# A change to a kernel

A Trainium2 kernel in raw Bass. Each change is traced through the code before it is run; then its result is given, and at the end why.

## The inputs

The reference program's inputs, by name, type and shape:

~~~text
x: float32 [32, 256, 256]
ctx_1024: float32 [32, 256, 256]
L0_xattn_Wq: float32 [256, 256]
L0_xattn_Wk: float32 [256, 256]
L0_xattn_Wv: float32 [256, 256]
L1_xattn_norm1_w: float32 [256]
L1_xattn_norm1_b: float32 [256]
L1_xattn_norm2_w: float32 [256]
L1_xattn_norm2_b: float32 [256]
L1_xattn_norm3_w: float32 [256]
L1_xattn_norm3_b: float32 [256]
L1_xattn_gamma1: float32 [256]
L1_xattn_gamma2: float32 [256]
L1_xattn_fc1_w: float32 [4, 256]
L1_xattn_fc1_b: float32 [4]
L1_xattn_fc2_w: float32 [256, 4]
L1_xattn_fc2_b: float32 [256]
~~~

## The kernel

This version passes the check below. Parts that the changes do not touch are left out, as marked.

~~~python
from contextlib import ExitStack
import concourse.bass as bass
from concourse import mybir
F32 = mybir.dt.float32
BF16 = mybir.dt.bfloat16
I32 = mybir.dt.int32
ALU = mybir.AluOpType
ACT = mybir.ActivationFunctionType
AX = mybir.AxisListType
P = 128
B = 32
N = 256
D = 256
NT = N // P
DC = D // P
TILES = B * NT
NH = 16
DK = D // NH
H = 4
U = H + 2
EPS = 1e-5
VW = 32
SCALE1 = float(D) ** -0.5
RSQRT_SEED = float(0x5F3759DF)
NEWTON = 3
NCHAIN = 9 + 3 * NEWTON
SLOTS_L = ((0, 1, 3), (3, 1, 2), (5, 1, 1))
SLOTS_R = ((0, 3, 2), (1, 3, 2), (2, 1, 1))
QUADS = B // 4
SLOT = 64
SU = 6 * U
CO = 2 * H + 2
SC = 6 * CO
HP = [(8 * o + 2 * i + e, 8 * o + 2 * i + e + 2) for o in range(2) for e in range(2) for i in (0, 2)]
NHP = len(HP)
COLS = {}
# ... lines 37 to 41 left out
NPAR = _n
def build(nc, x, ctx, x0t, c0t, wqt, wkt, wvt, params, out):
    stack = ExitStack()
    def sb(name, shape, dt=F32):
        return stack.enter_context(nc.sbuf_tensor(name, shape, dt))
    def sem(name):
        return stack.enter_context(nc.semaphore(name))
    psum = stack.enter_context(nc.psum_tensor("psum", [P, 8 * 512], F32))
    bank = [psum[:, 512 * i:512 * (i + 1)] for i in range(8)]
    def tiles(ap, w=256):
        return ap[:, 0:2 * w].rearrange("p (a b) -> p a b", a=2)
    par = sb("par", [P, NPAR])
    ident = sb("ident", [P, P])
    identb = sb("identb", [P, P], BF16)
    sel = sb("sel", [2 * VW, NT * P], BF16)
    meanw = sb("meanw", [P, P])
    scalew = sb("scalew", [P, P])
# ... lines 59 to 61 left out
    kTm = sb("kTm", [P, 2, 2, N])
    v1 = sb("v1", [P, NT, NH, VW])
    hmax = sb("hmax", [P, 4, NT])
    hsum = sb("hsum", [P, NT, NH])
# ... lines 66 to 74 left out
    XT, FT = sb("XT", [P, 2, DC, N]), sb("FT", [P, 2, DC, N])
    Fall = sb("Fall", [P, B * DC * N])
    nmax = sb("nmax", [P, 2, NT])
    E = sb("E", [P, 2, NT * N])
    PT = sb("PT", [P, 2, NT * N])
    V1 = sb("V1", [P, 4, NT, H + 1])
    OA = sb("OA", [P, QUADS, NT, 4, H + 1])
    a5c = sb("a5c", [P, DC, H + 1])
    MT = sb("MT", [P, DC, U])
    prodQ = sb("prodQ", [P, DC, (H + 1) ** 2])
    prodK = sb("prodK", [P, DC, U * U])
    Q = sb("Q", [P, (H + 1) ** 2])
    K = sb("K", [P, U * U])
# ... lines 88 to 100 left out
    cutR = wkT[:, :, :].rearrange("p c d -> p (c d)")[:, 0:TILES * U].rearrange("p (t k) -> p t k", k=U)
    sU = sb("sU", [P, 2, TILES, SLOT], BF16)
    sC = sb("sC", [P, TILES, SLOT], BF16)
    co = sb("co", [P, TILES, CO])
    Rt = sb("Rt", [P, DC, CO])
    Rcut = sb("Rcut", [P, DC, CO])
    stR = sb("stR", [P, DC, 2, SLOT], BF16)
    RT = sb("RT", [P, DC * P], BF16)
    sT = sb("sT", [P, 2, 2 * NT * P], BF16)
    nm2 = sb("nm2", [P, 2, 2, VW], BF16)
    nm2T = sb("nm2T", [2 * VW, 2, P], BF16)
    PT2 = sb("PT2", [P, 4, 2, NT * N])
    big = PT2[:, :, :, :].rearrange("p a m n -> p (a m n)")
    o2T = wqT
    OB = sb("OB", [P, TILES, U])
    rB = sb("rB", [P, TILES])
    cT = sb("cT", [P, 2, NT * P], BF16)
    fin = sb("fin", [P, 4, DC * N])
    oT = fin[:, 0:2, :]
    def c_(name, i=None, w=None):
        a, b = COLS[name]
        return par[:, a:b] if i is None else par[:, a + i:a + i + 1]
    par_in, q_in, k_in, v_in = sem("par_in"), sem("q_in"), sem("k_in"), sem("v_in")
    consts = sem("consts")
    q_mm, k_mm, v_mm = sem("q_mm"), sem("k_mm"), sem("v_mm")
    qT_ok, kT_ok, v1_ok = sem("qT_ok"), sem("kT_ok"), sem("v1_ok")
    s0_mm, max0_ok, exp0_ok = sem("s0_mm"), sem("max0_ok"), sem("exp0_ok")
    p0_mm, o0_mm = sem("p0_mm"), sem("o0_mm")
    oT_ok = [sem("oT_first"), sem("oT_second")]
    ot_mm = sem("ot_mm")
    pt0_ok = [sem("pt0_even"), sem("pt0_odd")]
    hsum_ok, tgt2_ok = sem("hsum_ok"), sem("tgt2_ok")
    c_in = [sem(f"c_in{j}") for j in range(4)]
    x_in = [sem(f"x_in{j}") for j in range(4)]
    y_ok, bn_ok = sem("y_ok"), sem("bn_ok")
    stat_ok, z_ok = sem("stat_ok"), sem("z_ok")
    xt_mm, yt_mm, XT_ok, FT_ok = sem("xt_mm"), sem("yt_mm"), sem("XT_ok"), sem("FT_ok")
    f_saved = [sem(f"f_saved{j}") for j in range(2)]
    s_mm, v_mm1, max_ok, exp_ok = sem("s_mm"), sem("v_mm1"), sem("max_ok"), sem("exp_ok")
    V1_ok, p_mm, PT_ok, o_mm, o_saved = sem("V1_ok"), sem("p_mm"), sem("PT_ok"), sem("o_mm"), sem("o_saved")
    alg = sem("alg")
    mean_mm, qk_mm, gelu_ok = sem("mean_mm"), sem("qk_mm"), sem("gelu_ok")
    r_mm, rt_ok, zero_ok = sem("r_mm"), sem("rt_ok"), sem("zero_ok")
    st_mm, sT_ok, right_ok = sem("st_mm"), sem("sT_ok"), sem("right_ok")
    s2_mm, max2_ok, m_mm, m_ok, s2m_mm = sem("s2_mm"), sem("max2_ok"), sem("m_mm"), sem("m_ok"), sem("s2m_mm")
    exp2_ok, o2_mm, o2_saved = sem("exp2_ok"), sem("o2_mm"), sem("o2_saved")
    o2T_ok, back_mm = sem("o2T_ok"), sem("back_mm")
    ct_mm, cT_ok, f_mm, fin_ok = sem("ct_mm"), sem("cT_ok"), sem("f_mm"), sem("fin_ok")
    out_done = [sem(f"out_done{j}") for j in range(4)]
    x_d = x.rearrange("b (p t) d -> b p (t d)", t=NT)
    c_d = ctx.rearrange("b (p t) d -> b p (t d)", t=NT)
    out_d = out.rearrange("b p c n -> b p (c n)")
    def phase(eng, step, first, last, g0, g1):
        for i in range(first, 4 * g0):
            step(i, i % 4, i // 4)
        with eng.Fori(g0, g1) as g:
            for j in range(4):
                step(g * 4 + j, j, g)
        for i in range(4 * g1, last):
            step(i, i % 4, i // 4)
    PAIRS = B // 2
    def live(i, k):
        return not isinstance(i, int) or 0 <= i + k < B
    def later(i, k):
        return not isinstance(i, int) or i + k >= 0
    ALG = {}
    def slots(to, w, place):
        a, step, n = place
        return to[:, :, 0:6 * w].rearrange("p t (s k) -> p t s k", k=w)[:, :, a:a + step * (n - 1) + 1:step, :]
    def repeated(v, n):
        return v.unsqueeze(2).to_broadcast([P, v.shape[1], n, v.shape[2]])
    def EH(n):
        return E[:, n, :] if n < 2 else PT2[:, 0, n - 2, :]
    SBANK = ((bank[3], bank[4]), (bank[2], bank[7]))
    def couple(v, q, t, half):
        first = 8 * q + 4 * t + 2 * half
        return v[:, first:first + 2, :].rearrange("p m r -> p (m r)")
    block = stack.enter_context(nc.Block())
    @block.sync
    def _(sp):
        sp.dma_start(par[:, :], params).then_inc(par_in, 16)
        for dst, src, arrived in ((x0T, x0t, q_in), (wqT, wqt, q_in), (c0T, c0t, k_in), (wkT, wkt, k_in),
                                  (wvT, wvt, v_in)):
            sp.dma_start(dst[:, :, :], src).then_inc(arrived, 16)
        def step(i, j, g):
            if live(i, 6):
                slot = (j + 6) % 4
                if later(i, 2):
                    sp.wait_ge(z_ok, 4 * (i + 3))
                sp.dma_start(cN[:, slot, :], c_d[i + 6, :, :]).then_inc(c_in[slot], 16)
                sp.dma_start(xN[:, slot, :], x_d[i + 6, :, :]).then_inc(x_in[slot], 16)
            if live(i, 1):
                sp.wait_ge(FT_ok, 2 * (i + 2))
                sp.dma_start(Fall[:, bass.ds((i + 1) * (DC * N), DC * N)],
                             FT[:, (j + 1) % 2, :, :].rearrange("p c n -> p (c n)"))\
                    .then_inc(f_saved[(j + 1) % 2], 16)
        phase(sp, step, -6, B, 1, 6)
        for s in f_saved:
            sp.wait_ge(s, 16 * (B // 2))
        for b in range(B):
            sp.wait_ge(fin_ok, b + 1)
            sp.dma_start(out_d[b, :, :], fin[:, b % 4, :]).then_inc(out_done[b % 4], 16)
        for s in out_done:
            sp.wait_ge(s, 16 * (B // 4))
    @block.vector
    def _(dve):
        count = [0]
        def link(ins, name=None):
            ins.then_inc(alg, 1)
            count[0] += 1
            dve.wait_ge(alg, count[0])
            if name:
                ALG[name] = count[0]
        def left_cuts(v, left, to, w):
            link(dve.tensor_copy(slots(to, w, SLOTS_L[0]), repeated(v, 3)))
            link(dve.tensor_tensor(left, v, to[:, :, 0:w], ALU.subtract))
            link(dve.tensor_copy(slots(to, w, SLOTS_L[1]), repeated(left, 2)))
            link(dve.tensor_tensor(to[:, :, 5 * w:6 * w], left, to[:, :, 3 * w:4 * w], ALU.subtract))
        def right_cuts(v, left, to, w):
            link(dve.tensor_copy(slots(to, w, SLOTS_R[0]), repeated(v, 2)))
            link(dve.tensor_copy(to[:, :, 5 * w:6 * w], v))
            link(dve.tensor_tensor(left, v, to[:, :, 0:w], ALU.subtract))
            link(dve.tensor_copy(slots(to, w, SLOTS_R[1]), repeated(left, 2)))
            link(dve.tensor_tensor(to[:, :, 2 * w:3 * w], left, to[:, :, w:2 * w], ALU.subtract))
# ... lines 225 to 242 left out
        for e, m in enumerate(("even", "odd")):
            dve.tensor_scalar(kTm[:, e, :, :], tiles(bank[1]), c_(m), None, ALU.mult).then_inc(kT_ok, 1)
        dve.wait_ge(qk_mm, 1)
        link(dve.tensor_copy(Q[:, :], bank[7][:, 0:(H + 1) ** 2]))
        link(dve.tensor_copy(K[:, :], bank[7][:, 64:64 + U * U]), "QK")
        for p in range(NHP + 1):
            if p < NHP:
# ... lines 250 to 252 left out
                for m in range(2):
                    dve.tensor_reduce(hmax[:, 2 * (p % 2) + m, :], tiles(SBANK[p % 2][m]), AX.X, ALU.max, negate=True)\
                        .then_inc(max0_ok, 1)
            if p >= 1:
# ... lines 257 to 260 left out
        dve.wait_ge(o0_mm, NHP)
        dve.tensor_copy(oT[:, 1, :], bank[1][:, :]).then_inc(oT_ok[1], 1)
        dve.wait_ge(ot_mm, 1)
        for t in range(NT):
# ... lines 265 to 271 left out
        def rsqrt(v, y, t, chain):
            chain(dve.tensor_scalar(y.bitcast(I32), v.bitcast(I32), 1, None, ALU.logical_shift_right))
            chain(dve.tensor_scalar(y.bitcast(I32), y.bitcast(I32), -1.0, RSQRT_SEED, ALU.mult, ALU.add))
            for _ in range(NEWTON):
                chain(dve.tensor_tensor(t, y, y, ALU.mult))
                chain(dve.scalar_tensor_tensor(t, t, -0.5, v, ALU.mult, ALU.mult))
                chain(dve.scalar_tensor_tensor(y, t, 1.5, y, ALU.add, ALU.mult))
        def output_operand(part):
            if part == 0:
                link(dve.tensor_tensor(g12[:, :], c_("g1"), c_("g2"), ALU.mult))
                for c in range(DC):
                    link(dve.tensor_scalar(Rt[:, c, 0:H], a5[:, c, 0:H], c_("g2", c), None, ALU.mult))
                    link(dve.tensor_scalar(Rt[:, c, H:CO], MT[:, c, :], g12[:, c:c + 1], None, ALU.mult))
                    link(dve.scalar_tensor_tensor(Rt[:, c, CO - 1:CO], a5[:, c, H:H + 1], c_("g2", c),
                                                  Rt[:, c, CO - 1:CO], ALU.mult, ALU.add))
                dve.wait_ge(zero_ok, 4)
            else:
                left_cuts(Rt[:, :, :], Rcut[:, :, :], stR[:, :, part - 1, :], CO)
                ALG["stR"] = count[0]
        def step(i, j, g):
            if isinstance(i, int) and 1 <= i <= 3:
                output_operand(i - 1)
            if live(i, 4):
# ... lines 295 to 300 left out
                if m == 1:
                    done = [(2 * g + (j + 4) // 2) * NCHAIN]
                    def inc(ins):
                        ins.then_inc(stat_ok, 1)
                        done[0] = done[0] + 1
                    def chain(ins):
                        inc(ins)
                        dve.wait_ge(stat_ok, done[0])
# ... lines 309 to 313 left out
                    inc(dve.tensor_tensor(apart, half[:, :, 1:2], half[:, :, 4:5], ALU.subtract))
                    inc(dve.tensor_tensor(total, half[:, :, 1:2], half[:, :, 4:5], ALU.add))
                    chain(dve.tensor_tensor(squares, half[:, :, 2:3], half[:, :, 5:6], ALU.add))
                    inc(dve.tensor_scalar(nmean[:, pr, :], mv[:, 0, :], -0.5, None, ALU.mult))
                    chain(dve.tensor_tensor(apart, apart, apart, ALU.mult))
                    chain(dve.scalar_tensor_tensor(vps[:, pr, :], mv[:, 1, :], D / 4.0, mv[:, 2, :], ALU.mult, ALU.add))
                    chain(dve.tensor_scalar(vps[:, pr, :], vps[:, pr, :], 1.0 / D, EPS, ALU.mult, ALU.add))
                    rsqrt(vps[:, pr, :], rstd[:, pr, :], nwt[:, pr, :], chain)
            if live(i, 0):
                dve.wait_ge(s_mm, i + 1)
                if later(i, -2):
                    dve.wait_ge(exp_ok, 2 * i - 2)
                dve.tensor_reduce(nmax[:, j % 2, :], tiles(bank[2 + j % 2]), AX.X, ALU.max, negate=True)\
                    .then_inc(max_ok, 1)
                dve.wait_ge(v_mm1, i + 1)
# ... lines 329 to 339 left out
        def spread(ap, w):
            return ap.unsqueeze(2).to_broadcast([P, TILES, w])
        def quadratic(dst, v, m, n):
            w = big[:, 0:TILES * n * n].rearrange("p (t j i) -> p t j i", t=TILES, j=n)
            link(dve.tensor_tensor(w, v.unsqueeze(2).to_broadcast([P, TILES, n, n]),
                                   m.rearrange("p (j i) -> p j i", j=n).unsqueeze(1).to_broadcast([P, TILES, n, n]),
                                   ALU.mult))
            link(dve.tensor_reduce(dst, w, AX.X, ALU.add))
        dve.wait_ge(o_saved, B)
        oa = OA[:, :, :, :, :].rearrange("p q t i k -> p (q t i) k")
        ut = u[:, :, :]
        link(dve.reciprocal(rA[:, :].unsqueeze(2), oa[:, :, H:H + 1]))
        link(dve.tensor_tensor(hpre[:, :, :], oa[:, :, 0:H], spread(rA[:, :], H), ALU.mult))
        link(dve.tensor_tensor(hpre[:, :, :], hpre[:, :, :], c_("fc1b").unsqueeze(1).to_broadcast([P, TILES, H]),
                               ALU.add), "hpre")
        dve.wait_ge(gelu_ok, 1)
        quadratic(W5[:, :, :], ha[:, :, :], Q[:, :], H + 1)
        link(dve.tensor_tensor(W5[:, :, :], W5[:, :, :], ha[:, :, :], ALU.mult))
        link(dve.tensor_reduce(var[:, :], W5[:, :, :], AX.X, ALU.add))
        link(dve.tensor_scalar(var[:, :], var[:, :], EPS, None, ALU.add))
        rsqrt(var[:, :], r3[:, :], t3[:, :], link)
        link(dve.tensor_tensor(ut[:, :, 0:H + 1], ha[:, :, :], spread(r3[:, :], H + 1), ALU.mult), "u")
        quadratic(uK[:, :, :], ut, K[:, :], U)
        dve.wait_ge(zero_ok, 8)
        left_cuts(uK[:, :, :], cut[:, :, 0:U], sU[:, 0, :, :], U)
        ALG["left"] = count[0]
        def maxima(p):
            r = p % 2
            dve.wait_ge(s2_mm, p + 1)
            if p >= 2:
                dve.wait_ge(m_mm, p - 1)
            dve.tensor_reduce(nm2[:, r, :, 0:NT], psum[:, 1024 * r:1024 * (r + 1)].rearrange("p (m t k) -> p m t k", m=2, t=NT),
                              AX.X, ALU.max, negate=True).then_inc(max2_ok, 1)
        def collected(q):
            dve.wait_ge(o2_mm, q + 1)
            if q >= 2:
                dve.wait_ge(back_mm, q - 1)
            dve.tensor_copy(o2T[:, q % 2, :], bank[6][:, 0:N]).then_inc(o2T_ok, 1)
        def returned(q):
            dve.wait_ge(back_mm, q + 1)
            dve.tensor_copy(OB[:, 8 * q:8 * (q + 1), :],
                            bank[7][:, 0:NT * P].rearrange("p (t k) -> p t k", k=VW)[:, :, 0:U]).then_inc(o2_saved, 1)
        for p in range(PAIRS):
            maxima(p)
            if p % 2 == 1 and p >= 3:
                collected((p - 3) // 2)
            if p % 2 == 0 and p >= 4:
                returned((p - 4) // 2)
        collected(QUADS - 1)
        returned(QUADS - 2)
        returned(QUADS - 1)
        dve.wait_ge(o2_saved, QUADS)
        ob = OB[:, :, :]
        link(dve.reciprocal(rB[:, :].unsqueeze(2), ob[:, :, U - 1:U]))
        link(dve.tensor_tensor(co[:, :, H:CO - 1], ob[:, :, 0:H + 1], spread(rB[:, :], H + 1), ALU.mult))
        link(dve.tensor_copy(co[:, :, 0:H], ha[:, :, 0:H]))
        right_cuts(co[:, :, :], cut[:, :, :], sC[:, :, :], CO)
        ALG["sC"] = count[0]
        for b in range(B):
            dve.wait_ge(f_mm, b + 1)
            if b >= 4:
                dve.wait_ge(out_done[b % 4], 16 * (b // 4))
            dve.tensor_tensor(fin[:, b % 4, :], bank[b % 4], Fall[:, b * (DC * N):(b + 1) * (DC * N)], ALU.add)\
                .then_inc(fin_ok, 1)
    @block.gpsimd
    def _(pool):
        pool.memset(ident[:, :], 0.0).then_inc(consts, 1)
        pool.memset(identb[:, :], 0.0).then_inc(consts, 1)
        pool.memset(sel[:, :], 0.0).then_inc(consts, 1)
        pool.wait_ge(consts, 3)
        pool.affine_select(out=ident[:, :], in_=ident[:, :], compare_op=ALU.not_equal, fill=1.0, base=0,
                           pattern=[[-1, P]], channel_multiplier=1).then_inc(consts, 1)
        pool.affine_select(out=identb[:, :], in_=identb[:, :], compare_op=ALU.not_equal, fill=1.0, base=0,
                           pattern=[[-1, P]], channel_multiplier=1).then_inc(consts, 1)
        for m in range(2):
            if m == 1:
                pool.wait_ge(consts, 6)
            pool.affine_select(out=sel[:, :], in_=sel[:, :], compare_op=ALU.not_equal, fill=1.0, base=-VW * m,
                               pattern=[[-1, NT], [0, P]], channel_multiplier=1).then_inc(consts, 1)
        pool.memset(meanw[:, :], 1.0 / D).then_inc(consts, 1)
        pool.memset(scalew[:, :], SCALE1).then_inc(consts, 1)
        pool.memset(v1[:, :, :, DK:DK + 1], 1.0).then_inc(consts, 1)
        pool.memset(V1[:, :, :, H:H + 1], 1.0).then_inc(consts, 1)
        pool.memset(v1[:, :, :, DK + 1:VW], 0.0).then_inc(consts, 1)
        pool.memset(ha[:, :, H:H + 1], 1.0).then_inc(zero_ok, 1)
        pool.memset(u[:, :, U - 1:U], 1.0).then_inc(zero_ok, 1)
        pool.memset(co[:, :, CO - 1:CO], 1.0).then_inc(zero_ok, 1)
        pool.memset(stR[:, :, :, :], 0.0).then_inc(zero_ok, 1)
        pool.memset(nm2[:, :, :, :], 0.0).then_inc(zero_ok, 1)
        for side in range(2):
            pool.memset(sU[:, side, :, SU:SLOT], 0.0).then_inc(zero_ok, 1)
        pool.memset(sC[:, :, SC:SLOT], 0.0).then_inc(zero_ok, 1)
        def step(i, j, g):
# ... lines 433 to 437 left out
            if live(i, 5):
                slot = (j + 5) % 4
                use = g * 4 + j + 5 - slot
                if isinstance(i, int) and i + 5 == 0:
                    pool.wait_ge(tgt2_ok, NT)
                pool.wait_ge(x_in[slot], use * 4 + 16)
                pool.tensor_tensor(xN[:, slot, :], xN[:, slot, :], tgt2[:, :, :].rearrange("p t d -> p (t d)"),
                                   ALU.add).then_inc(y_ok, 1)
            if live(i, 3):
                for t in range(2 * NT):
# ... lines 448 to 450 left out
                    pool.tensor_scalar(dst[:, zslot, cols], src[:, zslot, cols], nmean[:, pair, k:k + 1],
                                       rstd[:, pair, k:k + 1], ALU.add, ALU.mult).then_inc(z_ok, 1)
        phase(pool, step, -5, B, 1, 6)
        pool.wait_ge(alg, ALG["u"])
        pool.wait_ge(zero_ok, 8)
        to = sU[:, 1, :, :]
        def rlink(ins):
            ins.then_inc(right_ok, 1)
        rlink(pool.tensor_copy(slots(to, U, SLOTS_R[0]), repeated(u[:, :, :], 2)))
        rlink(pool.tensor_copy(to[:, :, 5 * U:6 * U], u[:, :, :]))
        pool.wait_ge(right_ok, 2)
        rlink(pool.tensor_tensor(cutR[:, :, :], u[:, :, :], to[:, :, 0:U], ALU.subtract))
        pool.wait_ge(right_ok, 3)
        rlink(pool.tensor_copy(slots(to, U, SLOTS_R[1]), repeated(cutR[:, :, :], 2)))
        pool.wait_ge(right_ok, 4)
        rlink(pool.tensor_tensor(to[:, :, 2 * U:3 * U], cutR[:, :, :], to[:, :, U:2 * U], ALU.subtract))
    @block.scalar
    def _(act):
        act.wait_ge(q_mm, 1)
        act.activation(qT[:, :, :], tiles(bank[0]), ACT.Copy, scale=float(DK) ** -0.5).then_inc(qT_ok, 1)
        act.wait_ge(v_mm, 1)
        act.wait_ge(consts, 10)
        for t in range(NT):
            act.activation(v1[:, t, :, 0:DK], bank[2][:, t * D:(t + 1) * D].rearrange("p (h k) -> p h k", h=NH),
                           ACT.Copy).then_inc(v1_ok, 1)
        for p in range(NHP + 1):
            if p == 6:
                act.wait_ge(o0_mm, NHP // 2)
                act.activation(oT[:, 0, :], bank[0][:, :], ACT.Copy).then_inc(oT_ok[0], 1)
            if p < NHP:
                for m in range(2):
# ... lines 482 to 485 left out
                    for t in range(NT):
                        act.activation(EH(n)[:, t * N:(t + 1) * N], SBANK[p % 2][m][:, t * N:(t + 1) * N], ACT.Exp,
                                       bias=hmax[:, n, t:t + 1]).then_inc(exp0_ok, 1)
            if p >= 1:
                act.wait_ge(p0_mm, 2 * p - 1)
                if p >= 2:
                    act.wait_ge(o0_mm, p - 1)
                act.activation(PT[:, 0, :], bank[5][:, :], ACT.Copy).then_inc(pt0_ok[0], 1)
        def step(i, j, g):
            n = (j + 1) % 2
            if live(i, 1):
                act.wait_ge(yt_mm, i + 2)
                if later(i, -1):
                    act.wait_ge(s_mm, i)
                    act.wait_ge(f_saved[n], (g * 4 + j + 1 - n) * 8)
                for c in range(DC):
                    act.activation(FT[:, n, c, :], bank[1][:, c * N:(c + 1) * N], ACT.Identity,
# ... lines 503 to 508 left out
            if live(i, 0):
# ... lines 510 to 512 left out
                for t in range(NT):
                    act.activation(E[:, j % 2, t * N:(t + 1) * N], bank[2 + j % 2][:, t * N:(t + 1) * N], ACT.Exp,
                                   bias=nmax[:, j % 2, t:t + 1]).then_inc(exp_ok, 1)
            if live(i, -1):
                act.wait_ge(p_mm, i)
                if later(i, -3):
                    act.wait_ge(o_mm, i - 2)
                act.activation(PT[:, n, :], bank[4 + n][:, :], ACT.Copy).then_inc(PT_ok, 1)
        phase(act, step, -1, B + 1, 1, 7)
        act.wait_ge(r_mm, 1)
        act.activation(RT[:, :], bank[5][:, 0:DC * P // 2].bitcast(BF16), ACT.Copy).then_inc(rt_ok, 1)
        act.wait_ge(alg, ALG["hpre"])
        act.activation(ha[:, :, 0:H], hpre[:, :, :], ACT.Gelu).then_inc(gelu_ok, 1)
        def turned(p):
            act.wait_ge(st_mm, p + 1)
            if p >= 2:
                act.wait_ge(s2_mm, p - 1)
            act.activation(sT[:, p % 2, :], bank[4][:, 0:NT * P].bitcast(BF16), ACT.Copy).then_inc(sT_ok, 1)
        def maxima_turned(p):
            act.wait_ge(m_mm, p + 1)
            if p >= 2:
                act.wait_ge(s2m_mm, p - 1)
            act.activation(nm2T[:, p % 2, :], bank[5][0:2 * VW, 0:P // 2].bitcast(BF16), ACT.Copy).then_inc(m_ok, 1)
        def weights(p):
            act.wait_ge(s2m_mm, p + 1)
            if p >= 4:
                act.wait_ge(o2_mm, p // 2 - 1)
            act.activation(PT2[:, p % 4, :, :].rearrange("p m n -> p (m n)"),
                           psum[:, 1024 * (p % 2):1024 * (p % 2 + 1)], ACT.Exp).then_inc(exp2_ok, 1)
        turned(0)
        turned(1)
        for p in range(PAIRS):
            maxima_turned(p)
            if p + 2 < PAIRS:
                turned(p + 2)
            weights(p)
        for p in range(PAIRS):
            act.wait_ge(ct_mm, p + 1)
            if p >= 2:
                act.wait_ge(f_mm, 2 * p - 2)
            act.activation(cT[:, p % 2, :], bank[4 + p % 2][:, 0:NT * P // 2].bitcast(BF16), ACT.Copy).then_inc(cT_ok, 1)
    @block.tensor
    def _(pe):
        pe.wait_ge(par_in, 16)
        pe.wait_ge(consts, 9)
        a5 = c_("a5").rearrange("p (c k) -> p c k", c=DC)
        for c in range(DC):
            last = pe.matmul(bank[6][:, 0:H + 1], meanw[:, :], a5[:, c, :], start=c == 0, stop=c == DC - 1)
        last.then_inc(mean_mm, 1)
        for arrived, n, w, src, b, done in ((q_in, 32, wqT, x0T, 0, q_mm), (k_in, 32, wkT, c0T, 1, k_mm)):
            pe.wait_ge(arrived, n)
            for o in range(2):
                for c in range(DC):
                    last = pe.matmul(bank[b][:, o * N:(o + 1) * N], w[:, c, o * P:(o + 1) * P], src[:, c, :],
# ... lines 567 to 583 left out
        for p in range(NHP + 2):
            if p < NHP:
                if p >= 2:
                    pe.wait_ge(exp0_ok, 4 * (p - 1))
                for t in range(NT):
                    for m, h in enumerate(HP[p]):
                        o, q, e = h // 8, 32 * ((h % 8) // 2), h % 2
                        last = pe.matmul(SBANK[p % 2][m][:, t * N:(t + 1) * N], qT[q:q + 32, o, t * P:(t + 1) * P],
                                         kTm[q:q + 32, e, o, :], start=True, stop=True)
                last.then_inc(s0_mm, 1)
            if 1 <= p <= NHP:
# ... lines 595 to 597 left out
                for m in range(2):
                    pe.wait_ge(exp0_ok, 4 * (p - 1) + 2 * (m + 1))
                    n = 2 * ((p - 1) % 2) + m
                    for k in range(NT):
                        for t in range(NT):
                            last = pe.transpose(bank[5 + m][:, k * N + t * P:k * N + (t + 1) * P],
                                                EH(n)[:, t * N + k * P:t * N + (k + 1) * P], ident[:, :])
                    last.then_inc(p0_mm, 1)
            if p >= 2:
# ... lines 607 to 610 left out
                for k in range(NT):
                    for m, h in enumerate(HP[p - 2]):
                        four, row = h // 4, VW * (h % 4)
                        last = pe.matmul(bank[four // 2][row:row + VW, (four % 2) * N:(four % 2 + 1) * N],
                                         v1[:, k, h, :], PT[:, m, k * N:(k + 1) * N],
                                         start=k == 0, stop=k == NT - 1, skip_group_check=True)
                last.then_inc(o0_mm, 1)
        for group in range(NH // 4):
            pe.wait_ge(oT_ok[group // 2], 1)
            for t in range(NT):
                last = pe.transpose(bank[5 + t][:, group * P:(group + 1) * P],
                                    oT[:, group // 2, (group % 2) * N + t * P:(group % 2) * N + (t + 1) * P], ident[:, :])
        last.then_inc(ot_mm, 1)
        fc1 = fc1s
        def step(i, j, g):
            n = (j + 1) % 2
            if live(i, 1):
# ... lines 628 to 631 left out
                for b, z, done in ((0, zc, xt_mm), (1, zy, yt_mm)):
                    for c in range(DC):
                        for t in range(NT):
                            last = pe.transpose(bank[b][:, c * N + t * P:c * N + (t + 1) * P],
                                                z[:, (j + 1) % 4, t * D + c * P:t * D + (c + 1) * P], ident[:, :])
                    last.then_inc(done, 1)
            if live(i, 0):
# ... lines 639 to 654 left out
            if live(i, -1):
# ... lines 656 to 658 left out
                for k in range(NT):
                    for t in range(NT):
                        last = pe.transpose(bank[4 + n][:, k * N + t * P:k * N + (t + 1) * P],
                                            E[:, n, t * N + k * P:t * N + (k + 1) * P], ident[:, :])
                last.then_inc(p_mm, 1)
            if live(i, -2):
# ... lines 665 to 669 left out
                    pe.wait_ge(alg, ALG["QK"])
                for t in range(NT):
                    for k in range(NT):
                        last = pe.matmul(bank[7][:, t * (H + 1):(t + 1) * (H + 1)],
                                         PT[:, j % 2, k * N + t * P:k * N + (t + 1) * P], V1[:, (j + 2) % 4, k, :],
                                         start=k == 0, stop=k == NT - 1)
                last.then_inc(o_mm, 1)
        phase(pe, step, -1, B + 2, 1, 7)
        pe.wait_ge(PT_ok, B)
        pe.wait_ge(alg, ALG["stR"])
        for c in range(DC):
            last = pe.transpose(bank[5][:, c * P // 2:(c + 1) * P // 2].bitcast(BF16),
                                stR[:, c, :, :].rearrange("p m r -> p (m r)"), identb[:, :])
        last.then_inc(r_mm, 1)
        pe.wait_ge(rt_ok, 1)
        def turn(p):
            if p >= 1:
                pe.wait_ge(sT_ok, p)
            for side in range(2):
                for t in range(NT):
                    k = (side * NT + t) * P // 2
                    last = pe.transpose(bank[4][:, k:k + P // 2].bitcast(BF16), couple(sU[:, side, :, :], p // 2, t, p % 2),
                                        identb[:, :])
            last.then_inc(st_mm, 1)
        def scores(p):
            pe.wait_ge(sT_ok, p + 1)
            if p >= 2:
                pe.wait_ge(exp2_ok, p - 1)
            for k in range(NT):
                for m in range(2):
                    rows = slice(SLOT * m, SLOT * m + SU)
                    last = pe.matmul(bank[2 * (p % 2) + m][:, k * N:(k + 1) * N],
                                     sT[rows, p % 2, k * P:(k + 1) * P], sT[rows, p % 2, NT * P:2 * NT * P],
                                     start=k == 0, stop=True, skip_group_check=True)
            last.then_inc(s2_mm, 1)
        def maxima_turn(p):
            pe.wait_ge(max2_ok, p + 1)
            if p >= 1:
                pe.wait_ge(m_ok, p)
            pe.transpose(bank[5][0:2 * VW, 0:P // 2].bitcast(BF16), nm2[:, p % 2, :, :].rearrange("p m r -> p (m r)"),
                         identb[:, :]).then_inc(m_mm, 1)
        def shift(p):
            pe.wait_ge(m_ok, p + 1)
            for t in range(NT):
                for m in range(2):
                    rows = slice(VW * m, VW * m + NT)
                    last = pe.matmul(tiles(bank[2 * (p % 2) + m])[:, :, t * P:(t + 1) * P],
                                     sel[rows, t * P:(t + 1) * P],
                                     nm2T[rows, p % 2, :].unsqueeze(1).to_broadcast([NT, NT, P]), start=False, stop=True,
                                     skip_group_check=True)
            last.then_inc(s2m_mm, 1)
        def attend(q):
            pe.wait_ge(exp2_ok, 2 * q + 2)
            if q >= 1:
                pe.wait_ge(o2T_ok, q)
            for k in range(NT):
                for i in range(4):
                    last = pe.matmul(bank[6][VW * i:VW * i + U, 0:N], u[:, 8 * q + 4 * k + i, :],
                                     PT2[:, (2 * q + i // 2) % 4, i % 2, k * N:(k + 1) * N], start=k == 0, stop=k == NT - 1,
                                     skip_group_check=True)
            last.then_inc(o2_mm, 1)
        def back(q):
            pe.wait_ge(o2T_ok, q + 1)
            if q >= 1:
                pe.wait_ge(o2_saved, q)
            for t in range(NT):
                last = pe.transpose(bank[7][:, t * P:(t + 1) * P], o2T[:, q % 2, t * P:(t + 1) * P], ident[:, :])
            last.then_inc(back_mm, 1)
        pe.wait_ge(alg, ALG["left"])
        pe.wait_ge(right_ok, 5)
        pe.wait_ge(zero_ok, 8)
        turn(0)
        scores(0)
        turn(1)
        scores(1)
        for p in range(PAIRS):
            maxima_turn(p)
            if p % 2 == 0 and p >= 2:
                attend(p // 2 - 1)
            if p + 2 < PAIRS:
                turn(p + 2)
            shift(p)
            if p % 2 == 1 and p >= 3:
                back((p - 3) // 2)
            if p + 2 < PAIRS:
                scores(p + 2)
        attend(QUADS - 1)
        back(QUADS - 1)
        def turn3(p):
            if p >= 2:
                pe.wait_ge(cT_ok, p - 1)
            for t in range(NT):
                last = pe.transpose(bank[4 + p % 2][:, t * P // 2:(t + 1) * P // 2].bitcast(BF16),
                                    couple(sC, p // 2, t, p % 2), identb[:, :])
            last.then_inc(ct_mm, 1)
        pe.wait_ge(alg, ALG["sC"])
        turn3(0)
        for p in range(PAIRS):
            if p + 1 < PAIRS:
                turn3(p + 1)
            pe.wait_ge(cT_ok, p + 1)
            for m in range(2):
                rows = slice(SLOT * m, SLOT * m + SC)
                if p >= 2:
                    pe.wait_ge(fin_ok, p * 2 + m - 3)
                for c in range(DC):
                    last = pe.matmul(bank[2 * (p % 2) + m][:, c * N:(c + 1) * N], RT[rows, c * P:(c + 1) * P],
                                     cT[rows, p % 2, :], start=True, stop=True)
                last.then_inc(f_mm, 1)
    stack.close()
def kernel(**inputs):
# ... lines 781 to 784 left out
    def columns(v):
        return v.reshape(DC, P, -1).transpose(1, 0, 2).reshape(P, -1)
    def by_feature(m):
        return m.T.reshape(DC, P, -1).transpose(1, 0, 2)
    def tokens(m):
        return m.reshape(P, NT, D).transpose(1, 0, 2).reshape(N, D)
    even = (np.arange(P) // DK % 2 == 0).astype(np.float32)
    pieces = {
# ... lines 793 to 809 left out
    args = [nc.dram_tensor(k, v.shape, mybir.dt.from_np(v.dtype), kind="ExternalInput").ap() for k, v in arrays.items()]
    args.append(nc.dram_tensor("out", (B, P, DC, N), F32, kind="ExternalOutput").ap())
    build(nc, *args)
    got = run_bass_kernel_spmd(nc, [arrays], core_ids=[0]).results[0]["out"]
    return got.reshape(B, P, DC, NT, P).transpose(0, 4, 3, 2, 1).reshape(B, N, D)
~~~

## The check

Each version is built for the chip and then run in the instruction-level simulator with its race detector on. The run must end, and the outputs must be finite and agree with the reference within bounds. A version can fail by a data race, a semaphore race, a deadlock, NaN or inf, wrong values, a read of memory that it has not written, or a refusal by the build. The simulator fills memory that was never written with NaN and refuses most reads of bytes that still belong to an earlier tile. The race detector takes semaphore waits and drains, with what follows from them, as order. Queue order serves between TensorE's matmuls and transposes, except in the row-tile case below; on another engine it does not order a compute instruction's write after an earlier compute instruction's read, whatever the distance. It also counts as data races, when nothing orders them, two engines on one PSUM bank and 32-partition quadrant, reads included; two matmuls from different row tiles of one tiling mode into one bank and quadrant; and two Pool instructions in which different Q7 cores both read or both write the same 16 partitions, the cores being counted from each operand's start partition. A wait on an engine's compute instruction covers its earlier compute instructions. Most reads of SBUF or PSUM bytes last written under another tensor's name are refused, padding included.

## Change 1, to the kernel above

~~~diff
--- before.py
+++ after.py
@@ -115,8 +115,7 @@
     OB = sb("OB", [P, TILES, U])
     rB = sb("rB", [P, TILES])
     cT = sb("cT", [P, 2, NT * P], BF16)
-    fin = sb("fin", [P, 4, DC * N])
-    oT = fin[:, 0:2, :]
+    oT = sb("oT", [P, 2, DC * N])
     def c_(name, i=None, w=None):
         a, b = COLS[name]
         return par[:, a:b] if i is None else par[:, a + i:a + i + 1]
@@ -141,12 +140,13 @@
     alg = sem("alg")
     mean_mm, qk_mm, gelu_ok = sem("mean_mm"), sem("qk_mm"), sem("gelu_ok")
     r_mm, rt_ok, zero_ok = sem("r_mm"), sem("rt_ok"), sem("zero_ok")
-    st_mm, sT_ok, right_ok = sem("st_mm"), sem("sT_ok"), sem("right_ok")
+    st_mm, right_ok = sem("st_mm"), sem("right_ok")
+    sT_ok = [sem("sT_even"), sem("sT_odd")]
     s2_mm, max2_ok, m_mm, m_ok, s2m_mm = sem("s2_mm"), sem("max2_ok"), sem("m_mm"), sem("m_ok"), sem("s2m_mm")
     exp2_ok, o2_mm, o2_saved = sem("exp2_ok"), sem("o2_mm"), sem("o2_saved")
     o2T_ok, back_mm = sem("o2T_ok"), sem("back_mm")
     ct_mm, cT_ok, f_mm, fin_ok = sem("ct_mm"), sem("cT_ok"), sem("f_mm"), sem("fin_ok")
-    out_done = [sem(f"out_done{j}") for j in range(4)]
+    out_done = sem("out_done")
     x_d = x.rearrange("b (p t) d -> b p (t d)", t=NT)
     c_d = ctx.rearrange("b (p t) d -> b p (t d)", t=NT)
     out_d = out.rearrange("b p c n -> b p (c n)")
@@ -172,6 +172,8 @@
     def EH(n):
         return E[:, n, :] if n < 2 else PT2[:, 0, n - 2, :]
     SBANK = ((bank[3], bank[4]), (bank[2], bank[7]))
+    def scored(p):
+        return psum[:, 1024 * (p % 3):1024 * (p % 3 + 1)]
     def couple(v, q, t, half):
         first = 8 * q + 4 * t + 2 * half
         return v[:, first:first + 2, :].rearrange("p m r -> p (m r)")
@@ -199,9 +201,8 @@
             sp.wait_ge(s, 16 * (B // 2))
         for b in range(B):
             sp.wait_ge(fin_ok, b + 1)
-            sp.dma_start(out_d[b, :, :], fin[:, b % 4, :]).then_inc(out_done[b % 4], 16)
-        for s in out_done:
-            sp.wait_ge(s, 16 * (B // 4))
+            sp.dma_start(out_d[b, :, :], Fall[:, b * (DC * N):(b + 1) * (DC * N)]).then_inc(out_done, 16)
+        sp.wait_ge(out_done, 16 * B)
     @block.vector
     def _(dve):
         count = [0]
@@ -364,29 +365,35 @@
         left_cuts(uK[:, :, :], cut[:, :, 0:U], sU[:, 0, :, :], U)
         ALG["left"] = count[0]
         def maxima(p):
-            r = p % 2
             dve.wait_ge(s2_mm, p + 1)
             if p >= 2:
                 dve.wait_ge(m_mm, p - 1)
-            dve.tensor_reduce(nm2[:, r, :, 0:NT], psum[:, 1024 * r:1024 * (r + 1)].rearrange("p (m t k) -> p m t k", m=2, t=NT),
-                              AX.X, ALU.max, negate=True).then_inc(max2_ok, 1)
+            dve.tensor_reduce(nm2[:, p % 2, :, 0:NT], scored(p).rearrange("p (m t k) -> p m t k", m=2, t=NT), AX.X,
+                              ALU.max, negate=True).then_inc(max2_ok, 1)
+        def turned(p):
+            dve.wait_ge(st_mm, p + 1)
+            if p >= 2:
+                dve.wait_ge(s2_mm, p - 1)
+            dve.tensor_copy(sT[:, 1, :], bank[6][:, 0:NT * P].bitcast(BF16)).then_inc(sT_ok[1], 1)
         def collected(q):
             dve.wait_ge(o2_mm, q + 1)
             if q >= 2:
                 dve.wait_ge(back_mm, q - 1)
-            dve.tensor_copy(o2T[:, q % 2, :], bank[6][:, 0:N]).then_inc(o2T_ok, 1)
+            dve.tensor_copy(o2T[:, q % 2, :], bank[7][:, 0:N]).then_inc(o2T_ok, 1)
         def returned(q):
             dve.wait_ge(back_mm, q + 1)
             dve.tensor_copy(OB[:, 8 * q:8 * (q + 1), :],
-                            bank[7][:, 0:NT * P].rearrange("p (t k) -> p t k", k=VW)[:, :, 0:U]).then_inc(o2_saved, 1)
-        for p in range(PAIRS):
-            maxima(p)
-            if p % 2 == 1 and p >= 3:
-                collected((p - 3) // 2)
+                            bank[7][:, N:N + NT * P].rearrange("p (t k) -> p t k", k=VW)[:, :, 0:U]).then_inc(o2_saved, 1)
+        turned(1)
+        for p in range(PAIRS + 3):
             if p % 2 == 0 and p >= 4:
-                returned((p - 4) // 2)
-        collected(QUADS - 1)
-        returned(QUADS - 2)
+                collected((p - 4) // 2)
+            if p % 2 == 1 and p >= 5:
+                returned((p - 5) // 2)
+            if p < PAIRS:
+                maxima(p)
+            if p % 2 == 0 and 2 <= p < PAIRS - 1:
+                turned(p + 1)
         returned(QUADS - 1)
         dve.wait_ge(o2_saved, QUADS)
         ob = OB[:, :, :]
@@ -395,12 +402,12 @@
         link(dve.tensor_copy(co[:, :, 0:H], ha[:, :, 0:H]))
         right_cuts(co[:, :, :], cut[:, :, :], sC[:, :, :], CO)
         ALG["sC"] = count[0]
+        for s in f_saved:
+            dve.wait_ge(s, 16 * (B // 2))
         for b in range(B):
+            own = Fall[:, b * (DC * N):(b + 1) * (DC * N)]
             dve.wait_ge(f_mm, b + 1)
-            if b >= 4:
-                dve.wait_ge(out_done[b % 4], 16 * (b // 4))
-            dve.tensor_tensor(fin[:, b % 4, :], bank[b % 4], Fall[:, b * (DC * N):(b + 1) * (DC * N)], ALU.add)\
-                .then_inc(fin_ok, 1)
+            dve.tensor_tensor(own, bank[b % 4], own, ALU.add).then_inc(fin_ok, 1)
     @block.gpsimd
     def _(pool):
         pool.memset(ident[:, :], 0.0).then_inc(consts, 1)
@@ -527,25 +534,27 @@
             act.wait_ge(st_mm, p + 1)
             if p >= 2:
                 act.wait_ge(s2_mm, p - 1)
-            act.activation(sT[:, p % 2, :], bank[4][:, 0:NT * P].bitcast(BF16), ACT.Copy).then_inc(sT_ok, 1)
+            act.activation(sT[:, 0, :], bank[6][:, 0:NT * P].bitcast(BF16), ACT.Copy).then_inc(sT_ok[0], 1)
         def maxima_turned(p):
             act.wait_ge(m_mm, p + 1)
             if p >= 2:
                 act.wait_ge(s2m_mm, p - 1)
-            act.activation(nm2T[:, p % 2, :], bank[5][0:2 * VW, 0:P // 2].bitcast(BF16), ACT.Copy).then_inc(m_ok, 1)
+            act.activation(nm2T[:, p % 2, :], bank[6][0:2 * VW, NT * P:NT * P + P // 2].bitcast(BF16), ACT.Copy).then_inc(m_ok, 1)
         def weights(p):
             act.wait_ge(s2m_mm, p + 1)
             if p >= 4:
                 act.wait_ge(o2_mm, p // 2 - 1)
             act.activation(PT2[:, p % 4, :, :].rearrange("p m n -> p (m n)"),
-                           psum[:, 1024 * (p % 2):1024 * (p % 2 + 1)], ACT.Exp).then_inc(exp2_ok, 1)
+                           scored(p), ACT.Exp).then_inc(exp2_ok, 1)
         turned(0)
-        turned(1)
+        turned(2)
+        maxima_turned(0)
         for p in range(PAIRS):
-            maxima_turned(p)
-            if p + 2 < PAIRS:
-                turned(p + 2)
+            if p + 1 < PAIRS:
+                maxima_turned(p + 1)
             weights(p)
+            if p % 2 == 1 and p + 3 < PAIRS:
+                turned(p + 3)
         for p in range(PAIRS):
             act.wait_ge(ct_mm, p + 1)
             if p >= 2:
@@ -684,36 +693,39 @@
         pe.wait_ge(rt_ok, 1)
         def turn(p):
             if p >= 1:
-                pe.wait_ge(sT_ok, p)
+                pe.wait_ge(sT_ok[(p - 1) % 2], (p + 1) // 2)
+            if p >= 3:
+                pe.wait_ge(m_ok, p - 1)
             for side in range(2):
                 for t in range(NT):
                     k = (side * NT + t) * P // 2
-                    last = pe.transpose(bank[4][:, k:k + P // 2].bitcast(BF16), couple(sU[:, side, :, :], p // 2, t, p % 2),
+                    last = pe.transpose(bank[6][:, k:k + P // 2].bitcast(BF16), couple(sU[:, side, :, :], p // 2, t, p % 2),
                                         identb[:, :])
             last.then_inc(st_mm, 1)
         def scores(p):
-            pe.wait_ge(sT_ok, p + 1)
-            if p >= 2:
-                pe.wait_ge(exp2_ok, p - 1)
+            pe.wait_ge(sT_ok[p % 2], p // 2 + 1)
+            if p >= 3:
+                pe.wait_ge(exp2_ok, p - 2)
             for k in range(NT):
                 for m in range(2):
                     rows = slice(SLOT * m, SLOT * m + SU)
-                    last = pe.matmul(bank[2 * (p % 2) + m][:, k * N:(k + 1) * N],
+                    last = pe.matmul(bank[2 * (p % 3) + m][:, k * N:(k + 1) * N],
                                      sT[rows, p % 2, k * P:(k + 1) * P], sT[rows, p % 2, NT * P:2 * NT * P],
                                      start=k == 0, stop=True, skip_group_check=True)
             last.then_inc(s2_mm, 1)
         def maxima_turn(p):
             pe.wait_ge(max2_ok, p + 1)
-            if p >= 1:
-                pe.wait_ge(m_ok, p)
-            pe.transpose(bank[5][0:2 * VW, 0:P // 2].bitcast(BF16), nm2[:, p % 2, :, :].rearrange("p m r -> p (m r)"),
+            k = min(p + 2, PAIRS - 1)
+            pe.wait_ge(sT_ok[k % 2], k // 2 + 1)
+            pe.wait_ge(sT_ok[(k - 1) % 2], (k - 1) // 2 + 1)
+            pe.transpose(bank[6][0:2 * VW, NT * P:NT * P + P // 2].bitcast(BF16), nm2[:, p % 2, :, :].rearrange("p m r -> p (m r)"),
                          identb[:, :]).then_inc(m_mm, 1)
         def shift(p):
             pe.wait_ge(m_ok, p + 1)
             for t in range(NT):
                 for m in range(2):
                     rows = slice(VW * m, VW * m + NT)
-                    last = pe.matmul(tiles(bank[2 * (p % 2) + m])[:, :, t * P:(t + 1) * P],
+                    last = pe.matmul(tiles(bank[2 * (p % 3) + m])[:, :, t * P:(t + 1) * P],
                                      sel[rows, t * P:(t + 1) * P],
                                      nm2T[rows, p % 2, :].unsqueeze(1).to_broadcast([NT, NT, P]), start=False, stop=True,
                                      skip_group_check=True)
@@ -721,19 +733,17 @@
         def attend(q):
             pe.wait_ge(exp2_ok, 2 * q + 2)
             if q >= 1:
-                pe.wait_ge(o2T_ok, q)
+                pe.wait_ge(o2_saved, q)
             for k in range(NT):
                 for i in range(4):
-                    last = pe.matmul(bank[6][VW * i:VW * i + U, 0:N], u[:, 8 * q + 4 * k + i, :],
+                    last = pe.matmul(bank[7][VW * i:VW * i + U, 0:N], u[:, 8 * q + 4 * k + i, :],
                                      PT2[:, (2 * q + i // 2) % 4, i % 2, k * N:(k + 1) * N], start=k == 0, stop=k == NT - 1,
                                      skip_group_check=True)
             last.then_inc(o2_mm, 1)
         def back(q):
             pe.wait_ge(o2T_ok, q + 1)
-            if q >= 1:
-                pe.wait_ge(o2_saved, q)
             for t in range(NT):
-                last = pe.transpose(bank[7][:, t * P:(t + 1) * P], o2T[:, q % 2, t * P:(t + 1) * P], ident[:, :])
+                last = pe.transpose(bank[7][:, N + t * P:N + (t + 1) * P], o2T[:, q % 2, t * P:(t + 1) * P], ident[:, :])
             last.then_inc(back_mm, 1)
         pe.wait_ge(alg, ALG["left"])
         pe.wait_ge(right_ok, 5)
@@ -742,19 +752,22 @@
         scores(0)
         turn(1)
         scores(1)
-        for p in range(PAIRS):
-            maxima_turn(p)
+        turn(2)
+        maxima_turn(0)
+        shift(0)
+        for p in range(PAIRS + 2):
+            if p + 1 < PAIRS:
+                maxima_turn(p + 1)
             if p % 2 == 0 and p >= 2:
                 attend(p // 2 - 1)
-            if p + 2 < PAIRS:
-                turn(p + 2)
-            shift(p)
             if p % 2 == 1 and p >= 3:
                 back((p - 3) // 2)
             if p + 2 < PAIRS:
                 scores(p + 2)
-        attend(QUADS - 1)
-        back(QUADS - 1)
+            if p + 1 < PAIRS:
+                shift(p + 1)
+            if p + 3 < PAIRS:
+                turn(p + 3)
         def turn3(p):
             if p >= 2:
                 pe.wait_ge(cT_ok, p - 1)
~~~

### Trace

1. The hunks in order.
 - `fin` (8192 B per partition) goes. `oT` becomes its own tensor (4096 B).
 - `sT_ok` becomes a pair, even and odd. `out_done` becomes one semaphore.
 - `scored(p)` is new: banks 2*(p%3) and 2*(p%3)+1, so banks 0 to 5.
 - The sync engine stores from `Fall`, with one closing wait of 16*B.
 - Vector: `maxima` reads `scored(p)`; a new `turned` reads bank 6 into `sT[:, 1, :]`; `collected` reads bank 7 columns 0..255; `returned` reads bank 7 columns 256..511; the loop runs to PAIRS + 3.
 - Vector tail: waits on `f_saved`, then an in-place add into `Fall`.
 - Scalar: `turned` reads bank 6 into slot 0; `maxima_turned` reads bank 6 from column 256; `weights` reads `scored(p)`; the order of calls is new.
 - Tensor: `turn`, `scores`, `maxima_turn`, `shift`, `attend` and `back` get new banks and waits, and the main loop is reordered to run PAIRS + 2 trips.

2. Space and `oT`. SBUF use falls by 4096 B. The writers of `oT` are `act.activation(oT[:, 0, :], bank[0][:, :], ...)` and `dve.tensor_copy(oT[:, 1, :], bank[1][:, :])`. The reader, a PE transpose, first waits on `oT_ok[group // 2]`. All bytes are written under the new name before the read.

3. Output path. Does the in-place add overwrite `Fall` while a save DMA is landing there? Both save semaphores are waited to 16*(B//2) = 256, their full total, before the first add, so every save has landed. Each store waits `fin_ok` at b + 1, after the add. `out_done` is shared by DMAs in flight, where the Trainium skill's DMA page warns that intermediate counts are ambiguous. Here the only wait is for 16*32 = 512, the full sum, so that warning does not bite. The bank b%4 reads still hang on `f_mm`, and PE's reuse hangs on `fin_ok` as before.

4. Operand legality. The new Vector `turned` copies 512 BF16 elements from PSUM to SBUF: 256 FP32 columns bitcast give 512 BF16, and `sT[:, 1, :]` holds 2*NT*P = 512. Vector may read PSUM. The maxima transpose lands in bank 6 at FP32 columns 256..319, clear of the 0..255 used by `turn`. `attend` takes columns 0..255 of bank 7 and `back` takes 256..511. All fit in 512 columns.

5. Entry to the new banks. Does `turn(0)` meet an earlier reader of bank 6? PE waits `rt_ok`, which covers earlier Scalar instructions, and `alg` at `ALG["left"]`, which covers earlier Vector ones. `scores(2)` would write banks 4 and 5, where `RT` was read from bank 5; `rt_ok` closes that as well.

6. The PE prologue, with values.
 - `turn(0)`: `st_mm` = 1. Scalar `turned(0)` makes `sT_ok[0]` = 1.
 - `scores(0)` waits `sT_ok[0]` >= 1, writes banks 0 and 1, `s2_mm` = 1.
 - `turn(1)` waits `sT_ok[0]` >= 1, `st_mm` = 2. Vector `turned(1)` makes `sT_ok[1]` = 1.
 - `scores(1)` waits `sT_ok[1]` >= 1, writes banks 2 and 3, `s2_mm` = 2.
 - `turn(2)` waits `sT_ok[1]` >= 1, `st_mm` = 3. Scalar `turned(2)` waits `st_mm` >= 3 and `s2_mm` >= 1, then makes `sT_ok[0]` = 2.
 - `maxima_turn(0)`: `max2_ok` >= 1 comes from Vector `maxima(0)`. k = min(2, 15) = 2, so it waits `sT_ok[0]` >= 2, met, and `sT_ok[1]` >= 1, met. `m_mm` = 1.
 - `shift(0)` waits `m_ok` >= 1, given by Scalar `maxima_turned(0)`. `s2m_mm` = 1.
 Bank 6 in this stretch: the Scalar read of turn 0 ends before `turn(1)`, the Vector read of turn 1 ends before `turn(2)`, and the Scalar read of turn 2 ends before `maxima_turn(0)`. No two engines meet there.

7. First loop trip, p = 0. PE calls `maxima_turn(p + 1)`, that is `maxima_turn(1)`. `max2_ok` >= 2 comes from Vector `maxima(1)`, which needs only `s2_mm` >= 2. Next, `k = min(p + 2, PAIRS - 1)` with the inner p = 1 gives k = 3, so `pe.wait_ge(sT_ok[k % 2], k // 2 + 1)` is `sT_ok[1]` >= 2. Who gives the second increment?

8. The increments of `sT_ok[1]` come only from Vector `turned`. Its calls are `turned(1)` before the loop and `turned(p + 1)` for even p from 2, so the second is `turned(3)`. That begins with `dve.wait_ge(st_mm, p + 1)`, i.e. `st_mm` >= 4. PE has executed `turn(0)`, `turn(1)`, `turn(2)`, so `st_mm` = 3. The fourth is `turn(3)`, called by `if p + 3 < PAIRS: turn(p + 3)` at the end of this same trip p = 0, behind the blocked wait. PE waits for Vector, and Vector waits for PE.

9. Could another path free it? Vector at its loop p = 2 stops even earlier, in `maxima(2)`, on `s2_mm` >= 3. The third `s2_mm` increment is `scores(2)`, also after `maxima_turn(1)` in PE's stream. Scalar, after `maxima_turned(0)`, stands in `maxima_turned(1)` on `m_mm` >= 2, which is the increment of the blocked transpose. No other block increments `st_mm`, `s2_mm`, `sT_ok` or `m_mm`. The cycle is closed and does not depend on timing.

10. Is the bound an off-by-one seen from the wrong caller? In the call from the prologue, inner p = 0, turn(2) has been issued, so k = p + 2 is satisfiable. In the loop the latest turn issued before `maxima_turn(p + 1)` is turn(p + 2), while k demands outer p + 3. The mismatch is real, and the min with 15 hides it only at the end. The second wait, for k - 1 = 2 in trip 0, would be met.

11. Remaining places, briefly. Vector `collected` covers q = 0..7 at p = 4..18 and `returned` covers 0..6, then 7. Scalar `turned` covers the even p 0..14 and Vector the odd 1..15, each once. `scores(3)` returns to banks 0 and 1 after `exp2_ok` >= 1, which is `weights(0)`. `attend(q)` waits `o2_saved` >= q, so Vector has left bank 7. These counts match, but PE never arrives at them.

12. Weighing. The early accesses, up to `shift(0)`, are ordered, and no illegal operand was found. The wait `sT_ok[1]` >= 2 inside `maxima_turn(1)` cannot be met on any schedule, since its source `turn(3)` sits later in PE's own stream. The forecast is a hang, with PE, Vector and Scalar all waiting and the sync engine waiting on `fin_ok`.

Verdict before the run: it deadlocks (chance of passing: 3 in 100).

### Result

The version deadlocked.

~~~text
DeadlockException: Deadlock detected!
simulate(): machine quiescent with 8 timeline(s) still parked — deadlock:
  Core 0: DVE waits for PE, PE waits for DVE.
  The program has branches, so an instruction said to be still to come may never run.
  Core 0: DVE is stuck at I-1002 (EventSemaphore, just before kernel.py:371): s2_mm (Sem161) is 2 and must be >= 3. PE I-2594 (Matmult, kernel.py:712) would add 1, but comes 5 instructions after I-2588, where PE is stuck; 13 more instructions would add to it.
  Core 0: PE is stuck at I-2588 (EventSemaphore, just before kernel.py:721): sT_odd (Sem160) is 1 and must be >= 2. DVE I-1006 (TensorCopy, kernel.py:377) would add 1, but comes 3 instructions after I-1002, where DVE is stuck; 6 more instructions would add to it.
  Core 0: SP is stuck at I-220 (DMACopy, kernel.py:204): fin_ok (Sem174) is 0 and must be >= 1. DVE I-1122 (TensorTensor, kernel.py:410) would add 1, but comes 74 instructions after I-1002, where DVE is stuck; 31 more instructions would add to it.
  Core 0: PL is stuck at I-3154 (EventSemaphore, just after kernel.py:473): barrier_Pool_Activation_PE_DVE_SP_gather (Sem96) is 0 and must be >= 4. SP I-3151 (Drain, just after kernel.py:204) would add 1, but comes 33 instructions after I-220, where SP is stuck; 3 more instructions would add to it.
  Core 0: ACT is stuck at I-1697 (Activation, kernel.py:542): m_mm (Sem163) is 1 and must be >= 2. PE I-2589 (Matmult, kernel.py:721) would add 1, but comes 1 instruction 
~~~

## Trying a fix

Steps 7 to 10 found this fault: DVE's `s2_mm` 2 of 3 is `maxima(2)` awaiting `scores(2)`, and PE's `sT_odd` 1 of 2 is `maxima_turn(1)` awaiting `turned(3)`. The bound must name the latest turn issued: 2 at p = 0, otherwise p + 1, capped at 15.

~~~diff
--- before.py
+++ after.py
@@ -716,5 +716,5 @@
         def maxima_turn(p):
             pe.wait_ge(max2_ok, p + 1)
-            k = min(p + 2, PAIRS - 1)
+            k = min(max(p + 1, 2), PAIRS - 1)
             pe.wait_ge(sT_ok[k % 2], k // 2 + 1)
             pe.wait_ge(sT_ok[(k - 1) % 2], (k - 1) // 2 + 1)
~~~

`maxima_turn(1)` now needs only turns 1 and 2, both copied out, so `scores(2)` and `turn(3)` follow. Each later call still waits for the last issued turn, which keeps bank 6 readers apart from PE. Counts recounted through `attend(7)` and `back(7)` close. The remaining risk is a race or a value fault in the three-pair bank rotation that the hang hid; none was found. Chance of passing: 88 in 100.

The patched version passed the check.

The run confirms that the waits close and that the detector finds no race in the three-pair rotation, the shared bank 6 or the in-place output, in the simulator; the patched version was not run on a chip. It cures the fault: the transpose still waits for the readers of the latest turn, and no part of the change is given up. The same bound has no second printed place to mend.

## Why change 1 failed

The deciding rule comes from the code: a wait can be met only if its increment does not itself depend on work behind the wait in the same engine's stream. Before the change, `maxima_turn` wrote bank 5 and `turn` bank 4, so `maxima_turn` had to await no reader of a turn; its waits on `max2_ok` and `m_ok` were fed by PE work already issued. The Trainium skill's page on debugging hangs lists unsatisfiable semaphore waits as a cause, so a chip would hang too (not run).

The trace in hindsight. The forecast of a hang was right. Steps 7 and 8 decided it, and step 9 rightly ruled out another way to free PE, placing Vector and Scalar where the message shows them. The result confirms that the prologue runs through `shift(0)`, since PE stopped in the loop's first trip. The patched version's pass supports the later counts of step 11 and the output path of step 3, in the simulator. No deciding step rested on left-out lines.

To carry over. When a software pipeline is reordered, check that no wait depends, directly or through another engine, on work that the waiting engine issues only after that wait; running the prologue and the first loop trip with semaphore values shows it here.
